# A change to a kernel

A Trainium2 kernel in raw Bass. Each change is traced through the code before it is run; then its result is given, and at the end why.

## The inputs

The reference program's inputs, by name, type and shape:

~~~text
x: float32 [1250, 768]
src: int32 [20000]
dst: int32 [20000]
L0_gnn_W1: float32 [768, 768]
L0_gnn_a_src1: float32 [8, 96]
L0_gnn_a_dst1: float32 [8, 96]
L0_gnn_b1: float32 [768]
L0_gnn_W2: float32 [768, 768]
L0_gnn_a_src2: float32 [1, 768]
L0_gnn_a_dst2: float32 [1, 768]
L0_gnn_b2: float32 [768]
L0_ffn_Wg: float32 [768, 4]
L0_ffn_bg: float32 [4]
L0_ffn_We: float32 [4, 768, 8]
L0_ffn_be: float32 [4, 8]
L0_ffn_W1: float32 [4, 8, 768, 384]
L0_ffn_b1: float32 [4, 8, 384]
L0_ffn_W2: float32 [4, 8, 384, 768]
L0_ffn_b2: float32 [4, 8, 768]
~~~

## The kernel

This version passes the check below. Parts that the changes do not touch are left out, as marked.

~~~python
import concourse.bass as bass
from concourse import mybir
from contextlib import ExitStack
F32 = mybir.dt.float32
F32R = mybir.dt.float32r
BF16 = mybir.dt.bfloat16
I32 = mybir.dt.int32
I16 = mybir.dt.int16
F16 = mybir.dt.float16
U16 = mybir.dt.uint16
ALU = mybir.AluOpType
ACT = mybir.ActivationFunctionType
AX = mybir.AxisListType
P = 128
N = 1250
NT = -(-N // P)
NP = NT * P
TAIL = N - (NT - 1) * P
D = 768
KD = D // P
HALF = D // 2
EDGES = 20000
EP = -(-EDGES // (2 * P))
ET = 2 * EP
H1 = 8
# ... lines 26 to 44 left out
ROW = KD * HID
# ... lines 46 to 50 left out
LN_EPS = 1e-5
NOT_A_NEIGHBOUR = -1e30
PARTS = ((0, 512), (512, 512), (1024, 256))
# ... lines 54 to 57 left out
    return s.early[-1]
def node_features(nc, s, x, w1, edge_src, edge_dst, att1):
    with ExitStack() as ctx:
        def sb(name, shape, dt=F32):
            return ctx.enter_context(nc.sbuf_tensor(name, shape, dt))
        def sem(name):
            return semaphore(nc, s, name)
        xs = sb("xs", [P, NT, D])
        w1_raw = sb("w1_raw", [P, KD, D])
        w1_t = sb("w1_t", [P, KD, D])
# ... lines 68 to 78 stand in the diff
        dst_f = sb("dst_f", [P, ET])
        dst_hi = sb("dst_hi", [P, ET])
        tile_ids_i = sb("tile_ids_i", [P, 2], I32)
        tile_ids = sb("tile_ids", [P, 2])
        tile_rev = sb("tile_rev", [P, 2])
        block_i = sb("block_i", [P, NT], I32)
        block_lo = sb("block_lo", [P, NT])
        block_hi = sb("block_hi", [P, NT])
        tmax = sb("tmax", [P, 2])
        tmin = sb("tmin", [P, 2])
        hit = sb("hit", [P, 2, NT])
        ge = sb("ge", [P, 2, NT])
        span = sb("span", [P, 2, 2 * NT])
        span_col = sb("span_col", [2 * NT, 1])
        span_row = sb("span_row", [1, 2 * NT])
        span_fix = sb("span_fix", [1, 2 * NT])
        span_i = sb("span_i", [1, 2 * NT], I32)
# ... lines 96 to 117 stand in the diff
            @block.gpsimd
            def _(pool):
                pool.dma_start(att_col[:, :, :], att1).then_inc(a_in, 16)
                nc.gpsimd.memset(s.ident[:, :], 0.0).then_inc(id_done, 1)
# ... lines 122 to 127 stand in the diff
                                        channel_multiplier=1).then_inc(consts, 1)
                pool.wait_ge(a_in, 16)
                for a in range(2):
                    nc.gpsimd.affine_select(out=att_low[:, a], compare_op=ALU.is_ge, fill=0.0,
                                            in_=att_col[:, a].unsqueeze(2).broadcast_to([P, KD, H1]),
                                            base=0, pattern=[[P, KD], [-C1, H1]],
                                            channel_multiplier=1).then_inc(diag_low, 1)
                pool.wait_ge(diag_low, 2)
                for a in range(2):
# ... lines 137 to 142 stand in the diff
                def then(ins):
# ... lines 144 to 149 stand in the diff
                nc.vector.tensor_copy(s.src_f[:, :], edge_i[:, 0])
                then(nc.vector.tensor_copy(dst_f[:, :], edge_i[:, 1]))
                nc.vector.tensor_scalar(s.dst_neg[:, :], dst_f[:, :], -1.0, None, ALU.mult)
                nc.vector.tensor_scalar(dst_hi[:, :], dst_f[:, :], 0.0, 4.0 * NP, ALU.is_lt, ALU.mult)
                dve.wait_ge(consts, 4)
                nc.vector.tensor_copy(tile_ids[:, :], tile_ids_i[:, :])
                nc.vector.tensor_copy(block_lo[:, :], block_i[:, :])
                then(nc.vector.memset(span[:, :, :], 0.0))
                nc.vector.tensor_scalar(block_hi[:, :], block_lo[:, :], float(P - 1), None, ALU.add)
                nc.vector.tensor_scalar(tile_rev[:, :], tile_ids[:, :], -1.0, float(ET), ALU.mult, ALU.add)
# ... lines 160 to 165 stand in the diff
                nc.vector.tensor_reduce(tmax[0:rest, 1:2], ps_m[0:rest, P:2 * P], AX.X, ALU.max)
                nc.vector.tensor_reduce(tmin[:, 0:1], ps_m[:, 2 * P:3 * P], AX.X, ALU.min)
# ... lines 168 to 186 stand in the diff
                                             ALU.mult, ALU.add))
                then(nc.vector.tensor_scalar(span_fix[:, NT:2 * NT], span_row[:, 0:NT], -1.0, None, ALU.add))
                then(nc.vector.tensor_tensor(span_fix[:, 0:NT], span_fix[:, 0:NT], span_fix[:, NT:2 * NT],
# ... lines 190 to 254 stand in the diff
                    nc.tensor.transpose(ps_m[:, 2 * c * P:(2 * c + 1) * P], src[:, 0:P], s.ident[:, :])
# ... lines 256 to 268 stand in the diff
                        pe.wait_ge(w1t_kept, j - 1)
                    for k in range(KD):
# ... lines 271 to 306 stand in the diff
            return ctx.enter_context(nc.sbuf_tensor(name, shape, dt))
        def sem(name):
            return semaphore(nc, s, name)
        HOTS = 4
        al_src = sb("al_src", [P, H1, N])
        xt_hi = sb("xt_hi", [P, 2, KD, P], F32R)
        counts = sb("counts", [P, NP])
        mask = sb("mask", [P, NP], BF16)
        junk = sb("junk", [P, 2, NP], BF16)
        one_src = sb("one_src", [P, HOTS, 2, NP], BF16)
# ... lines 317 to 323 left out
        xhi_made, xlo_made, h_summed, h_kept = sem("xhi_made"), sem("xlo_made"), sem("h_summed"), sem("h_kept")
        src_made, away_made, dst_made, onehot_used = (sem("src_made"), sem("away_made"), sem("dst_made"),
                                                      sem("onehot_used"))
        counted, counts_kept, turned, turned_kept = sem("counted"), sem("counts_kept"), sem("turned"), sem("turned_kept")
        mask_made, maxed = sem("mask_made"), sem("maxed")
        mask_out = sem("mask_out")
        def edge_tiles(eng, t):
            first = eng.value_load(s.ranges[0:1, t:t + 1], min_val=0, max_val=EP - 1)
            end = eng.value_load(s.ranges[0:1, t + NT:t + NT + 1], min_val=1, max_val=EP)
            return eng.Fori(first, end)
        with nc.Block() as block:
            @block.sync
            def _(sp):
                sp.dma_start(al_src[:, :, :], s.al_dram.ap()[0:H1, 0:N].rearrange("(o h) n -> o h n", o=1)
                             .broadcast_to([P, H1, N])).then_inc(al_in, 16)
                for t in range(NT):
                    sp.wait_ge(mask_made, t + 1)
                    sp.dma_start(s.mask_dram.ap()[t], mask[:, :]).then_inc(mask_out, 16)
                sp.wait_ge(mask_out, 16 * NT)
            @block.gpsimd
            def _(pool):
                nc.gpsimd.memset(s.h_ext[:, :, :, C1:C1 + 1], 1.0).then_inc(ones_set, 1)
                pool.wait_ge(ones_set, 1)
            @block.scalar
            def _(act):
                made = act.alloc_register("made_act")
                act.reg_mov(made, 0)
                def split_x(t):
                    nc.scalar.activation(xt_hi[:, t % 2], s.x_t[:, t], ACT.Copy).then_inc(xhi_made, 1)
                def keep_turned(t):
                    act.wait_ge(turned, t + 1)
                    nc.scalar.activation(
                        s.count[:, 0:8, t * P:(t + 1) * P],
                        ps_t[:, 0:2, :].rearrange("p a (b n) -> p (a b) n", n=P), ACT.Copy)
                    nc.scalar.activation(
                        s.count[:, 8:NT, t * P:(t + 1) * P],
                        ps_t[:, 2, 0:2 * P].rearrange("p (b n) -> p b n", n=P), ACT.Copy).then_inc(turned_kept, 1)
                split_x(0)
                split_x(1)
                for t in range(NT):
                    with edge_tiles(act, t) as e:
                        m = act.snap(made)
                        act.wait_ge(onehot_used, m + 1)
                        for q in range(2):
                            last = nc.scalar.activation(away[:, m % 2, q, :], s.column[:, t * P:(t + 1) * P],
                                                        ACT.Abs, bias=s.dst_neg[:, bass.ds(2 * e + q, 1)])
# ... lines 370 to 380 left out
                    nc.scalar.activation(counts[:, 0:1024], ps_c[:, 0:2, :].rearrange("p a n -> p (a n)"), ACT.Copy)
                    nc.scalar.activation(counts[:, 1024:NP], ps_c[:, 2, 0:256], ACT.Copy).then_inc(counts_kept, 1)
                    act.wait_ge(h_summed, t + 1)
                    for half in range(2):
                        last = nc.scalar.activation(
                            s.h_ext[:, t, 4 * half:4 * half + 4, 0:C1],
                            ps_h[:, half, 0:HALF].rearrange("p (h c) -> p h c", c=C1), ACT.Copy)
# ... lines 388 to 392 left out
            def _(dve):
# ... lines 394 to 396 left out
                def one_hots(t):
                    with edge_tiles(dve, t) as e:
                        m = dve.snap(made)
                        dve.wait_ge(onehot_used, m + 1)
                        for q in range(2):
                            last = nc.vector.tensor_scalar(one_src[:, m % HOTS, q, :], s.column[:, :],
                                                           s.src_f[:, bass.ds(2 * e + q, 1)], None, ALU.is_equal)
                        last.then_inc(src_made, 1)
                        dve.reg_add(made, made, 1)
                def largest(t):
# ... lines 407 to 410 left out
                    nc.vector.tensor_scalar(mask[:, :], counts[:, :], 0.0, NOT_A_NEIGHBOUR,
                                            ALU.is_equal, ALU.mult).then_inc(mask_made, 1)
                    dve.wait_ge(al_in, 16)
                    dve.wait_ge(mask_made, t + 1)
                    for h in range(H1):
                        if t * H1 + h >= 2:
                            dve.wait_ge(maxed, t * H1 + h - 1)
                        nc.vector.tensor_tensor_reduce(
                            junk[:, h % 2, 0:N], mask[:, 0:N], al_src[:, h, :], 1.0,
                            2.0 * NOT_A_NEIGHBOUR, ALU.add, ALU.max, s.al_max[:, t, h:h + 1]).then_inc(maxed, 1)
                def rest_x(t):
                    dve.wait_ge(xhi_made, t + 1)
                    nc.vector.tensor_tensor(s.x_lo[:, t], s.x_t[:, t], xt_hi[:, t % 2].bitcast(F32),
                                            ALU.subtract).then_inc(xlo_made, 1)
# ... lines 425 to 432 left out
            def _(pe):
                pe.sem_inc(onehot_used, HOTS)
# ... lines 435 to 437 left out
                for t in range(NT):
                    if t:
                        pe.wait_ge(counts_kept, t)
                    for c, (at, width) in enumerate(PARTS):
                        nc.tensor.matmul(ps_c[:, c, 0:width], zeros[:, :], zeros[:, 0:1].broadcast_to([P, width]),
                                         start=True, stop=False)
                    with edge_tiles(pe, t) as e:
# ... lines 445 to 447 left out
                        for q in range(2):
                            for c, (at, width) in enumerate(PARTS):
                                last = nc.tensor.matmul(ps_c[:, c, 0:width], one_dst[:, m % HOTS, q, :],
                                                        one_src[:, m % HOTS, q, at:at + width],
# ... lines 452 to 454 left out
                    for c, (at, width) in enumerate(PARTS):
                        last = nc.tensor.matmul(ps_c[:, c, 0:width], zeros[:, :], zeros[:, 0:1].broadcast_to([P, width]),
# ... lines 457 to 461 left out
                    for half in range(2):
                        at = half * HALF
                        for k in range(KD):
                            hi, lo = xt_hi[:, t % 2, k, :], s.x_lo[:, t, k, :]
                            for n, (a, b) in enumerate(((hi, s.w1_hi), (hi, s.w1_lo), (lo, s.w1_hi))):
                                last = nc.tensor.matmul(ps_h[:, half, 0:HALF], a, b[:, k, at:at + HALF],
# ... lines 468 to 473 left out
                    for b in range(NT):
                        last = nc.tensor.transpose(ps_t[:, b // 4, (b % 4) * P:(b % 4 + 1) * P],
                                                   counts[:, b * P:(b + 1) * P], s.ident[:, :])
                    last.then_inc(turned, 1)
def attend_by_head(nc, s, bias1, w2, w2_t, att2):
    with ExitStack() as ctx:
        def sb(name, shape, dt=F32):
            return ctx.enter_context(nc.sbuf_tensor(name, shape, dt))
        def sem(name):
            return ctx.enter_context(nc.semaphore(name))
# ... lines 484 to 505 left out
        wa = sb("wa2", [C1, H1, 2])
# ... lines 507 to 510 left out
        ps_al = ctx.enter_context(nc.psum_tensor("ps_al2", [P, 512], F32))
# ... lines 512 to 521 left out
        cols_in, w2_in, wa_summed, wa_kept, pads_set = (sem("w2_cols_in"), sem("w2_in"), sem("wa2_summed"),
# ... lines 523 to 526 left out
        def over_heads(eng, head):
            head(0, 0, 0, first=True)
            with eng.Fori(0, H1 // 2 - 1) as i:
# ... lines 530 to 532 left out
        with nc.Block() as block:
            @block.sync
            def _(sp):
# ... lines 536 to 546 left out
                stored = [0]
                def store_g(h, u):
                    sp.wait_ge(elued, h + 3)
                    now = g_head[:, u, :].rearrange("p (t n) -> p t n", n=P)
                    for k in range(h * C1 // P, (h * C1 + C1 - 1) // P + 1):
                        a, b = max(h * C1, k * P), min(h * C1 + C1, k * P + P)
                        for first, end in (((0, 2), (2, NT)) if h == H1 - 1 else ((0, NT),)):
                            sp.dma_start(s.g[a - k * P:b - k * P, first:end, k, :],
                                         now[a - h * C1:b - h * C1, first:end, :]).then_inc(g_out, 16)
                            stored.append(stored[-1] + 16)
                    store_end[h] = stored[-1]
# ... lines 558 to 594 left out
            def _(pool):
                def stage_head(h, u):
                    nc.gpsimd.tensor_copy(h_head[:, u], s.h_ext[:, :, bass.ds(h, 1), :]
                                          .rearrange("p t o c -> p (t o) c")).then_inc(head_set, 1)
                def stage_terms(h, u):
                    nc.gpsimd.tensor_copy(wa_now[:, u, :].rearrange("p (c w) -> p c w", w=WIDE_AL)[:, :, 0:2],
                                          wa[:, bass.ds(h, 1), :].broadcast_to([C1, 3, 2])).then_inc(wa_set, 1)
# ... lines 602 to 604 left out
                pool.wait_ge(wa_kept, 1)
# ... lines 606 to 609 left out
                with pool.Fori(0, H1 // 2 - 1) as i:
# ... lines 611 to 617 left out
            def _(act):
                act.wait_ge(rel_turned, 1)
                for c, (at, width) in enumerate(PARTS):
                    act.wait_ge(rel_turned, c + 1)
                    nc.scalar.activation(rel_rows[:, at:at + width], ps_r[0:16, 0:width],
                                         ACT.Copy).then_inc(rel_kept, 1)
                act.sem_inc(out_kept, 2)
                act.wait_ge(bias_in, 32)
                def keep_out(h, u):
                    act.wait_ge(mixed, (h + 1) * NT + 2)
                    act.wait_ge(elued, h + 1)
                    nc.scalar.activation(out_t[:, u, 0:1024].rearrange("p (a n) -> p a n", a=2),
                                         ps_o[u][0:C1 + 1, 0:2, :], ACT.Copy)
                    nc.scalar.activation(out_t[:, u, 1024:N], ps_o[u][0:C1 + 1, 2, 0:WID[2]],
                                         ACT.Copy).then_inc(out_kept, 1)
                def exp_out(h, u):
                    act.wait_ge(scaled, h + 3)
                    act.wait_ge(elued, h + 2)
                    nc.scalar.activation(neg_t[:, 0:N], out_t[0:C1, u, 0:N], ACT.Exp,
                                         bias=bias_col[:, bass.ds(h, 1)]).then_inc(neg_exped, 1)
                def head(h, i, u, first=False, last=False):
                    for t in range(NT):
                        slot = (2 * u + t) % RINGX
                        act.wait_ge(scored, h * NT + t + 1)
                        nc.scalar.activation(score[:, slot, 0:N], score[:, slot, 0:N], ACT.Exp,
                                             bias=s.al_col[:, t, bass.ds(h, 1)]).then_inc(exped, 1)
                        if t == 2 and not first:
                            keep_out(h - 1, 1 - u)
                        if t == 4 and first:
                            act.wait_ge(wa_summed, 1)
                            nc.scalar.activation(wa[:, :, :], ps_r[0:C1, 0:2 * H1]
                                                 .rearrange("p (k a) -> p k a", a=2), ACT.Copy).then_inc(wa_kept, 1)
                    if not first:
                        exp_out(h - 1, 1 - u)
                def split_w2(k):
                    nc.scalar.activation(s.w2_hi[:, k, :], w2_raw[:, k, :], ACT.Copy).then_inc(hi_made, 1)
# ... lines 654 to 666 left out
            def _(dve):
                n = [0]
                def then(ins):
                    n[0] += 1
                    ins.then_inc(rel_made, 1)
                    dve.wait_ge(rel_made, n[0])
# ... lines 673 to 679 left out
                nc.vector.tensor_scalar(bend[:, :, :], src, SLOPE - 1.0, None, ALU.mult).then_inc(cols_made, 1)
                dve.wait_ge(cols_made, 1)
                dve.sem_inc(joined, RINGX)
                dve.sem_inc(scaled, 2)
                dve.sem_inc(elued, 2)
                def make_score(h, t, u):
                    slot = (2 * u + t) % RINGX
                    dve.wait_ge(joined, h * NT + t + 1)
                    nc.vector.scalar_tensor_tensor(score[:, slot, 0:N], flat[u][:, 0:N], bend[:, t, bass.ds(h, 1)],
                                                   steep[u][:, 0:N], ALU.add, ALU.max).then_inc(scored, 1)
                def invert_sums(h, u):
                    dve.wait_ge(z_in, 16 * h + 16)
                    nc.vector.tensor_scalar(z_rows[:, u, :], z_rows[:, u, :], 1e-16, None,
                                            ALU.add).then_inc(z_done, 1)
                    dve.wait_ge(z_done, 2 * h + 1)
                    nc.vector.reciprocal(z_rows[:, u, :], z_rows[:, u, :]).then_inc(z_done, 1)
                def scale_out(h, i, u):
                    dve.wait_ge(scale_in[u], 16 * i + 16)
                    nc.vector.tensor_tensor(out_t[0:C1, u, 0:N], out_t[0:C1, u, 0:N], scale_t[:, u, 0:N],
                                            ALU.mult).then_inc(scaled, 1)
                def elu(h, u):
                    dve.wait_ge(neg_exped, h + 1)
                    nc.vector.tensor_scalar(neg_t[:, 0:N], neg_t[:, 0:N], 1.0, -1.0, ALU.min,
                                            ALU.add).then_inc(neg_made, 1)
# ... lines 704 to 706 left out
                    nc.vector.scalar_tensor_tensor(g_head[:, u, :], out_t[0:C1, u, :], bias_col[:, bass.ds(h, 1)],
                                                   neg_t[:, :], ALU.add, ALU.max).then_inc(elued, 1)
                def head(h, i, u, first=False, last=False):
                    for t in range(NT):
# ... lines 711 to 719 left out
                        nc.vector.scalar_tensor_tensor(prob[:, t % 2, 0:N], score[:, slot, 0:N], 1.0,
                                                       s.count[:, t, 0:N], ALU.min,
                                                       ALU.mult).then_inc(joined, 1)
# ... lines 723 to 729 left out
                def split_w2(k):
                    dve.wait_ge(hi_made, k + 1)
                    nc.vector.tensor_tensor(s.w2_lo[:, k, :], w2_raw[:, k, :],
                                            s.w2_hi[:, k, :].bitcast(F32), ALU.subtract).then_inc(lo_made, 1)
# ... lines 734 to 746 left out
            def _(pe):
                pe.sem_inc(mixed, 2)
                pe.sem_inc(al_added, 2)
# ... lines 750 to 791 left out
def second_layer(nc, s):
    with ExitStack() as ctx:
        def sb(name, shape, dt=F32):
            return ctx.enter_context(nc.sbuf_tensor(name, shape, dt))
        def sem(name):
            return ctx.enter_context(nc.semaphore(name))
# ... lines 798 to 801 left out
        SPANS = ((0, EDGE), (EDGE, WIDE))
        UNITS = ([(0, t) for t in range(7)] + [(1, t) for t in range(4)]
# ... lines 804 to 825 left out
        al_turned, al_kept, al_spread, ones_set = (sem("al2_turned"), sem("al2_kept"), sem("al2_spread"),
# ... lines 827 to 833 left out
        with nc.Block() as block:
            @block.sync
            def _(sp):
                def load_count(n):
                    span, t = UNITS[n]
                    at, width = SPANS[span]
                    sp.dma_start(count[:, n % COUNTS, 0:width], s.count_dram.ap()[:, t, at:at + width]) \
                      .then_inc(count_in[n % COUNTS], 16)
                def spread_rows(span):
                    at, width = SPANS[span]
                    sp.wait_ge(rel_kept, (1, 3)[span])
                    sp.dma_start(s.rel_dram.ap()[0:2, at:at + width], s.rows[0:2, at:at + width]).then_inc(rel_out, 16)
                    sp.wait_ge(rel_out, 16 * span + 16)
                    if span:
                        sp.wait_ge(maxed, NT)
                    sp.dma_start(steep[span], s.rel_dram.ap()[0:1, at:at + width].broadcast_to([P, width])) \
                      .then_inc(rows_in[span], 16)
                    sp.dma_start(flat[span], s.rel_dram.ap()[1:2, at:at + width].broadcast_to([P, width])) \
                      .then_inc(rows_in[span], 16)
# ... lines 853 to 872 left out
            def _(act):
                def split_g(t):
# ... lines 875 to 877 left out
                    nc.scalar.activation(g_hi[:, t % 2], s.g[:, t], ACT.Copy).then_inc(ghi_made, 1)
                def keep_h(t):
                    act.wait_ge(summed, t + 1)
                    nc.scalar.activation(s.h2_hi[:, t, 0:D].rearrange("p (b d) -> p b d", b=2),
                                         ps[t % 2][:, :, 0:HALF], ACT.Copy).then_inc(h_hi, 1)
                    if t + 2 < NT:
                        split_g(t + 2)
                def exp(n):
                    span, t = UNITS[n]
# ... lines 887 to 891 left out
                nc.scalar.activation(s.al2_col[:, :, :], ps_c[:, 0:2 * NT].rearrange("p (t a) -> p t a", a=2),
                                     ACT.Copy).then_inc(al_kept, 1)
# ... lines 894 to 896 left out
                nc.scalar.activation(s.rows[0:2, 0:EDGE], ps_c[0:2, 0:EDGE], ACT.Copy).then_inc(rel_kept, 1)
                keep_h(1)
                keep_h(2)
                for c, (at, width) in enumerate(PARTS[1:]):
                    act.wait_ge(rel_turned, c + 2)
                    nc.scalar.activation(s.rows[0:2, at:at + width], ps_all[0:2, c, 0:width],
                                         ACT.Copy).then_inc(rel_kept, 1)
# ... lines 904 to 910 left out
            def _(dve):
                n = [0]
                def then(ins):
                    n[0] += 1
                    ins.then_inc(step, 1)
                    dve.wait_ge(step, n[0])
# ... lines 917 to 923 left out
                def relate(first, end):
                    dve.wait_ge(maxed, end)
# ... lines 926 to 932 left out
                    nc.vector.scalar_tensor_tensor(rel[:, now, 1], dst, SLOPE, top[:, 1, now], ALU.mult,
                                                   ALU.subtract).then_inc(rel_made, 1)
                    then(nc.vector.tensor_scalar(bend[:, now], src, SLOPE - 1.0, None, ALU.mult))
                def rest_g(t):
                    dve.wait_ge(ghi_made, t + 1)
                    nc.vector.tensor_tensor(g_lo[:, t % 2], s.g[:, t], g_hi[:, t % 2].bitcast(F32),
                                            ALU.subtract).then_inc(glo_made, 1)
                def rest_h(t):
                    dve.wait_ge(h_hi, t + 1)
                    nc.vector.tensor_tensor(s.h2_lo[:, t, 0:D].rearrange("p (b d) -> p b d", b=2),
                                            ps[t % 2][:, :, 0:HALF],
                                            s.h2_hi[:, t, 0:D].bitcast(F32).rearrange("p (b d) -> p b d", b=2),
                                            ALU.subtract).then_inc(h_lo, 1)
# ... lines 946 to 949 left out
                def make_score(n):
                    span, t = UNITS[n]
                    if n >= SCORES:
                        dve.wait_ge(made, n - SCORES + 1)
                    dve.wait_ge(rows_in[span], 32)
                    nc.vector.scalar_tensor_tensor(score[:, n % SCORES, 0:SPANS[span][1]], flat[span], bend[:, t:t + 1],
                                                   steep[span], ALU.add, ALU.max).then_inc(scored, 1)
                def make_prob(n):
                    span, t = UNITS[n]
                    at, width = SPANS[span]
# ... lines 960 to 964 left out
                    nc.vector.scalar_tensor_tensor(s.prob2[:, t, at:at + width], score[:, n % SCORES, 0:width], 1.0,
                                                   count[:, n % COUNTS, 0:width], ALU.min, ALU.mult).then_inc(made, 1)
# ... lines 967 to 971 left out
                dve.wait_ge(al_kept, 1)
# ... lines 973 to 993 left out
            def _(pe):
# ... lines 995 to 1007 left out
                for t in range(NT):
                    if t == 1:
                        pe.wait_ge(al_kept, 1)
# ... lines 1011 to 1042 left out
        last = nc.tensor.matmul(ps[:, 0:NT], s.one_row[:, t, :], s.token_now[:, t, :],
                                start=(t == 0), stop=(t == NT - 1))
# ... lines 1045 to 1050 left out
def mix_and_route(nc, s, x, bias2, wg, we, bg, be, w1, w2, b2, out):
    with ExitStack() as ctx:
        def sb(name, shape, dt=F32):
            return ctx.enter_context(nc.sbuf_tensor(name, shape, dt))
        def sem(name):
            return ctx.enter_context(nc.semaphore(name))
# ... lines 1057 to 1070 left out
        stats = sb("stats2", [P, 2, 2, 6])
        mv = sb("mv2", [P, 2, 2])
        veps = sb("veps2", [P, 2, 1])
        half_neg = sb("half_neg", [P, 1])
        rstd = sb("rstd2", [P, 2, 1])
# ... lines 1076 to 1081 left out
        before = sb("before", [P, EG, EG], BF16)
# ... lines 1083 to 1109 left out
        ps_x = ctx.enter_context(nc.psum_tensor("ps_xf", [P, 2, 512], F32))
# ... lines 1111 to 1118 left out
        x_in = [sem("q_xt_in0"), sem("q_xt_in1")]
        phi_made, plo_made, mixed, x_biased = sem("q_phi_made"), sem("q_plo_made"), sem("q_mixed2"), sem("q_x_biased")
        x2_made, step, var_made, rooted, xf_made = (sem("q_x2_made"), sem("f_step"), sem("q_var_made"),
# ... lines 1122 to 1131 left out
        consts, filled, casts = sem("f_consts"), sem("q_filled"), sem("f_casts")
# ... lines 1133 to 1135 left out
        with nc.Block() as block:
            @block.sync
            def _(sp):
                for u in range(2):
                    sp.dma_start(x_in_t[:, u, :], x[u * P:(u + 1) * P, :]).then_inc(x_in[u], 16)
# ... lines 1141 to 1156 left out
                for t in range(NT):
                    u = t % 2
                    sp.wait_ge(x2_made, t + 1)
                    if t + 2 < NT:
                        sp.dma_start(x_in_t[:, u, :], x[(t + 2) * P:(t + 3) * P, :]).then_inc(x_in[u], 16)
# ... lines 1162 to 1184 left out
            def _(pool):
# ... lines 1186 to 1188 left out
                nc.gpsimd.memset(half_neg[:, :], -0.5).then_inc(consts, 1)
                nc.gpsimd.memset(before[:, :, :], 1.0).then_inc(consts, 1)
                nc.gpsimd.memset(upper[:, :], 1.0).then_inc(consts, 1)
                pool.wait_ge(consts, 3)
                nc.gpsimd.affine_select(out=before[:, :, :], in_=before[:, :, :], compare_op=ALU.is_gt, fill=0.0,
                                        base=0, pattern=[[1, EG], [-1, EG]],
                                        channel_multiplier=0).then_inc(consts, 1)
                nc.gpsimd.affine_select(out=upper[:, :], in_=upper[:, :], compare_op=ALU.is_gt, fill=0.0,
                                        base=0, pattern=[[1, P]], channel_multiplier=-1).then_inc(consts, 1)
                pool.wait_ge(consts, 5)
                nc.gpsimd.affine_select(out=upper_far[:, :], in_=upper[:, :], compare_op=ALU.not_equal, fill=-float(FAR),
                                        base=0, pattern=[[-1, P]], channel_multiplier=1).then_inc(consts, 1)
                nc.gpsimd.memset(most[:, 0:G], float(KE)).then_inc(consts, 1)
                nc.gpsimd.memset(most[:, G:SETS], float(KG)).then_inc(consts, 1)
                nc.gpsimd.memset(ones_b[:, :], 1.0).then_inc(consts, 1)
                nc.gpsimd.memset(s.tile_at[:, :, E:EL], 0.0).then_inc(consts, 1)
                nc.gpsimd.memset(s.row_at[:, :, E:EL], 0.0).then_inc(consts, 1)
                nc.gpsimd.memset(s.starts[:, :], LISTED).then_inc(consts, 1)
                nc.gpsimd.memset(passed[:, 0, :], 0.0).then_inc(consts, 1)
                nc.gpsimd.iota(node_i[:, :], [[P, NT]], base=0, channel_multiplier=1).then_inc(consts, 1)
                nc.gpsimd.iota(lane_i[:, 0:1], [[1, 1]], base=NP + 1, channel_multiplier=1).then_inc(consts, 1)
                nc.gpsimd.iota(tile_i[:, :], [[1, NT]], base=-P, channel_multiplier=0).then_inc(consts, 1)
                nc.gpsimd.iota(level_i[:, :], [[P, NT]], base=0, channel_multiplier=0).then_inc(consts, 1)
                nc.gpsimd.iota(s.list_i[:, :], [[0, LIST]], base=NP, channel_multiplier=1).then_inc(consts, 1)
                def bias_x(t):
                    pool.wait_ge(x_in[t % 2], 16 * (t // 2) + 16)
# ... lines 1215 to 1299 left out
                def then(ins):
                    n[0] += 1
                    ins.then_inc(step, 1)
                    dve.wait_ge(step, n[0])
# ... lines 1304 to 1540 left out
    at = piece * PIECE
# ... lines 1542 to 1545 left out
    at = piece * PIECE
    eng.dma_start(s.raw2[:, bass.ds(e % WRING, 1), at:at + PIECE].rearrange("p o m -> p (o m)"),
                  w2[bass.ds(e * HID + piece * P, P), :]).then_inc(s.w2_in[piece], 16)
def run_experts(nc, s, w1, b1, w2, out):
    with ExitStack() as ctx:
        def sb(name, shape, dt=F32):
            return ctx.enter_context(nc.sbuf_tensor(name, shape, dt))
        def sem(name):
            return ctx.enter_context(nc.semaphore(name))
        raw1, raw2, b1_all = s.raw1, s.raw2, s.b1_all
        w1_hi, w1_lo = sb("e1_hi", [P, 2, ROW], F32R), sb("e1_lo", [P, 2, ROW], F32R)
# ... lines 1557 to 1566 left out
        ps_x = ctx.enter_context(nc.psum_tensor("ps_xt", [P, 2, 512], F32))
# ... lines 1568 to 1612 left out
        with nc.Block() as block:
# ... lines 1614 to 1861 left out
            def _(pe):
                def turn_x(k):
                    pe.wait_ge(gathered, 16 * k + 16)
                    for c in range(KD):
                        last = nc.tensor.transpose(ps_x[:, c // 3, (c % 3) * P:(c % 3 + 1) * P],
                                                   rows[:, c * P:(c + 1) * P], s.ident[:, :])
                    last.then_inc(turned, 1)
# ... lines 1869 to 1921 left out
def program(nc, x, edge_src, edge_dst, w1, att1, bias1, w2, w2_t, att2, bias2, wg, we, bg, be, ew1, eb1, ew2, eb2, out):
    s = Shared()
    s.early = []
    with ExitStack() as ctx:
        def sb(name, shape, dt=F32, where=ctx, side="left"):
            return where.enter_context(nc.sbuf_tensor(name, shape, dt, side=side))
        s.al_dram = nc.dram_tensor("al_dram", [2 * H1, NP], F32)
# ... lines 1929 to 1934 left out
        s.ident = sb("ident", [P, P])
# ... lines 1936 to 1946 left out
                s.x_t = sb("x_t", [P, NT, KD, P], where=inputs1)
                s.x_lo = nc.alloc_sbuf_tensor_at("x_lo", [P, NT, KD, P], F32R, offset=at)
                s.w1_hi = sb("w1_hi", [P, KD, D], F32R, where=inputs1)
                s.w1_lo = sb("w1_lo", [P, KD, D], F32R, where=inputs1)
# ... lines 1951 to 1984 left out
        s.w2_in = [ctx.enter_context(nc.semaphore(f"e_w2_in{piece}")) for piece in range(3)]
# ... lines 1986 to 2041 left out
~~~

## The check

Each version is built for the chip and then run in the instruction-level simulator with its race detector on. The run must end, and the outputs must be finite and agree with the reference within bounds. A version can fail by a data race, a semaphore race, a deadlock, NaN or inf, wrong values, a read of memory that it has not written, or a refusal by the build. The simulator fills memory that was never written with NaN and refuses most reads of bytes that still belong to an earlier tile.

## Change 1, to the kernel above

~~~diff
--- before.py
+++ after.py
@@ -68,11 +68,13 @@
         att_col = sb("att_col", [P, 2, KD])
         att_low = sb("att_low", [P, 2, KD, H1])
         att_diag = sb("att_diag", [P, KD, 2, H1])
+        wa_rows = sb("n_wa_rows", [2 * H1, D])
         wa = sb("wa", [P, KD, 2 * H1])
         stats = sb("stats", [P, NT, 2, 6])
         mv = sb("mv", [P, NT, 2])
         veps = sb("veps", [P, NT])
-        rstd = sb("rstd", [P, 4, NT])
+        rstd = sb("rstd", [P, NT])
+        half_neg = sb("n_half_neg", [P, NT])
         xn = sb("xn", [P, 2, D])
         al_rows = sb("al_rows", [2 * H1, NP])
         edge_i = sb("edge_i", [P, 2, ET], I32)
@@ -96,22 +98,28 @@
         ps_x = ctx.enter_context(nc.psum_tensor("ps_x", [P, 2, 2, 512], F32))
         ps_al = ctx.enter_context(nc.psum_tensor("ps_al", [P, 3, 512], F32))
         ps_m = ctx.enter_context(nc.psum_tensor("ps_m", [P, 512], F32))
-        x_in, w_in, e_in, a_in = sem("x_in"), sem("w_in"), sem("e_in"), sem("a_in")
-        consts, dve_step, act_step = sem("consts"), sem("dve_step"), sem("act_step")
+        x_in = [sem(f"x_in{q}") for q in range(NT // 2)]
+        w_in, e_in, a_in = sem("w_in"), sem("e_in"), sem("a_in")
+        consts, dve_step, roots = sem("consts"), sem("dve_step"), sem("roots")
         edge_step, ranged = sem("edge_step"), sem("ranged")
         pe_edges, pe_w1t, w1t_kept = sem("pe_edges"), sem("pe_w1t"), sem("w1t_kept")
         diag_low = sem("diag_low")
         diag, pe_wa, wa_kept = sem("diag"), sem("pe_wa"), sem("wa_kept")
-        sqrt_done, normed, pe_xt, xt_kept = sem("sqrt_done"), sem("normed"), sem("pe_xt"), sem("xt_kept")
-        pe_al, al_kept, pe_alc, stored = sem("pe_al"), sem("al_kept"), sem("pe_alc"), sem("stored")
+        var_made, rooted = sem("n_var_made"), sem("n_rooted")
+        normed, pe_xt, xt_kept = sem("normed"), sem("pe_xt"), sem("xt_kept")
+        pe_al, al_kept, pe_alc = sem("pe_al"), sem("al_kept"), sem("pe_alc")
+        stored = sem("stored")
         split_hi = sem("split_hi")
-        id_done, stat_done = sem("id_done"), sem("stat_done")
+        id_done = sem("id_done")
         with nc.Block() as block:
             @block.sync
             def _(sp):
                 sp.dma_start(edge_i[:, 0], edge_src).then_inc(e_in, 16)
                 sp.dma_start(edge_i[:, 1], edge_dst).then_inc(e_in, 16)
-                sp.dma_start(xs[:, :, :], x.rearrange("(t p) d -> p t d", p=P)).then_inc(x_in, 16)
+                for q in range(NT // 2):
+                    sp.dma_start(xs[:, 2 * q:2 * q + 2, :],
+                                 x[2 * q * P:2 * (q + 1) * P, :].rearrange("(t p) d -> p t d", p=P)) \
+                      .then_inc(x_in[q], 16)
                 sp.wait_ge(al_kept, 3)
                 sp.dma_start(s.al_dram.ap(), al_rows[:, :]).then_inc(stored, 16)
                 sp.wait_ge(stored, 16)
@@ -122,6 +130,7 @@
                 nc.gpsimd.iota(tile_ids_i[:, :], [[P, 2]], base=0, channel_multiplier=1).then_inc(consts, 1)
                 nc.gpsimd.iota(block_i[:, :], [[P, NT]], base=0, channel_multiplier=0).then_inc(consts, 1)
                 nc.gpsimd.iota(s.column[:, :], [[1, NP]], base=0, channel_multiplier=0).then_inc(consts, 1)
+                nc.gpsimd.memset(half_neg[:, :], -0.5).then_inc(roots, 1)
                 pool.wait_ge(id_done, 1)
                 nc.gpsimd.affine_select(out=s.ident[:, :], in_=s.ident[:, :], compare_op=ALU.not_equal,
                                         fill=1.0, base=0, pattern=[[-1, P]],
@@ -137,6 +146,9 @@
                     nc.gpsimd.affine_select(out=att_diag[:, :, a, :], in_=att_low[:, a], compare_op=ALU.is_ge,
                                             fill=0.0, base=C1 - 1, pattern=[[-P, KD], [C1, H1]],
                                             channel_multiplier=-1).then_inc(diag, 1)
+                pool.wait_ge(roots, 1)
+                pool.wait_ge(var_made, 1)
+                nc.gpsimd.tensor_tensor(rstd[:, :], veps[:, :], half_neg[:, :], ALU.pow).then_inc(rooted, 1)
             @block.vector
             def _(dve):
                 step = [0]
@@ -144,6 +156,12 @@
                     step[0] += 1
                     ins.then_inc(dve_step, 1)
                     dve.wait_ge(dve_step, step[0])
+                def take_stats(q):
+                    dve.wait_ge(x_in[q], 16)
+                    for t in (2 * q, 2 * q + 1):
+                        for half in range(2):
+                            last = nc.vector.bn_stats(stats[:, t, half, :], xs[:, t, half * HALF:(half + 1) * HALF])
+                    return last
                 nc.vector.memset(tmax[:, :], -1.0)
                 then(nc.vector.memset(tmin[:, :], 2.0 * NP))
                 dve.wait_ge(e_in, 32)
@@ -160,6 +178,7 @@
                 nc.vector.tensor_scalar(tile_ids[:, :], tile_ids[:, :], 1.0, None, ALU.add)
                 nc.vector.tensor_tensor(dst_hi[:, :], dst_hi[:, :], dst_f[:, :],
                                         ALU.add).then_inc(edge_step, 1)
+                take_stats(0)
                 dve.wait_ge(pe_edges, 1)
                 rest = ET - P
                 nc.vector.tensor_reduce(tmax[:, 0:1], ps_m[:, 0:P], AX.X, ALU.max)
@@ -168,19 +187,25 @@
                 then(nc.vector.tensor_reduce(tmin[0:rest, 1:2], ps_m[0:rest, 3 * P:4 * P], AX.X, ALU.min))
                 for c in range(2):
                     nc.vector.tensor_scalar(ge[:, c], block_lo[:, :], tmax[:, c:c + 1], None, ALU.is_le)
-                then(nc.vector.memset(veps[:, :], 0.0))
+                then(take_stats(1))
                 for c in range(2):
                     nc.vector.scalar_tensor_tensor(hit[:, c], block_hi[:, :], tmin[:, c:c + 1], ge[:, c],
                                                    ALU.is_ge, ALU.mult)
-                then(nc.vector.memset(veps[:, :], 0.0))
+                then(take_stats(2))
                 for c in range(2):
                     nc.vector.tensor_scalar(span[:, c, 0:NT], hit[:, c], tile_ids[:, c:c + 1], None, ALU.mult)
                     last = nc.vector.tensor_scalar(span[:, c, NT:2 * NT], hit[:, c], tile_rev[:, c:c + 1],
                                                    None, ALU.mult)
                 last.then_inc(edge_step, 1)
+                take_stats(3)
                 dve.wait_ge(pe_edges, 2)
                 nc.vector.tensor_reduce(span_col[:, :], ps_m[0:2 * NT, 0:2 * P], AX.X,
                                         ALU.max).then_inc(edge_step, 1)
+                then(take_stats(4))
+                for t in range(NT):
+                    last = nc.vector.bn_aggr(mv[:, t, :], stats[:, t, :, :].rearrange("p a b -> p (a b)"))
+                then(last)
+                nc.vector.tensor_scalar(veps[:, :], mv[:, :, 1], LN_EPS, None, ALU.add).then_inc(var_made, 1)
                 dve.wait_ge(pe_edges, 3)
                 then(nc.vector.tensor_scalar(span_row[:, :], ps_m[0:1, 0:2 * NT], 1.0, None, ALU.max))
                 then(nc.vector.tensor_scalar(span_fix[:, 0:NT], ps_m[0:1, NT:2 * NT], -1.0, float(ET),
@@ -190,65 +215,65 @@
                                              ALU.min))
                 nc.vector.tensor_copy(span_i[:, 0:NT], span_fix[:, 0:NT])
                 then(nc.vector.tensor_scalar(span_i[:, NT:2 * NT], span_row[:, 0:NT], 1.0, None, ALU.add))
-                nc.vector.tensor_scalar(s.ranges[:, :], span_i[:, :], 1, None, ALU.arith_shift_right)
-                for j in range(KD):
-                    dve.wait_ge(pe_w1t, j + 1)
-                    nc.vector.tensor_copy(w1_t[:, j, :].rearrange("p (b d) -> p b d", b=2),
-                                          ps_x[:, j % 2, :, 0:HALF]).then_inc(w1t_kept, 1)
-                dve.wait_ge(x_in, 16)
-                with dve.Fori(0, NT) as t:
-                    for half in range(2):
-                        nc.vector.bn_stats(stats[:, bass.ds(t, 1), half, :],
-                                           xs[:, bass.ds(t, 1), half * HALF:(half + 1) * HALF]).then_inc(stat_done, 1)
-                dve.wait_ge(stat_done, 2 * NT)
+                nc.vector.tensor_scalar(s.ranges[:, :], span_i[:, :], 1, None,
+                                        ALU.arith_shift_right).then_inc(edge_step, 1)
+                dve.wait_ge(rooted, 1)
                 for t in range(NT):
-                    last = nc.vector.bn_aggr(mv[:, t, :], stats[:, t, :, :].rearrange("p a b -> p (a b)"))
-                then(last)
-                nc.vector.tensor_scalar(veps[:, :], mv[:, :, 1], LN_EPS, None, ALU.add).then_inc(stat_done, 1)
-                dve.wait_ge(sqrt_done, 1)
-                then(nc.vector.reciprocal(rstd[:, 1], rstd[:, 0]))
-                then(nc.vector.tensor_tensor(rstd[:, 2], rstd[:, 1], rstd[:, 1], ALU.mult))
-                then(nc.vector.tensor_tensor(rstd[:, 2], rstd[:, 2], veps[:, :], ALU.mult))
-                then(nc.vector.tensor_scalar(rstd[:, 2], rstd[:, 2], -0.5, 1.5, ALU.mult, ALU.add))
-                then(nc.vector.tensor_tensor(rstd[:, 3], rstd[:, 1], rstd[:, 2], ALU.mult))
-                with dve.Fori(0, NT // 2) as i:
-                    for u in range(2):
-                        t = 2 * i + u
-                        dve.wait_ge(xt_kept, t + 1)
-                        nc.vector.tensor_scalar(xn[:, u, :], xs[:, bass.ds(t, 1), :].rearrange("p o d -> p (o d)"),
-                                                mv[:, bass.ds(t, 1), 0:1].rearrange("p o d -> p (o d)"),
-                                                rstd[:, 3, bass.ds(t, 1)], ALU.subtract, ALU.mult).then_inc(normed, 1)
-                dve.wait_ge(split_hi, KD)
-                for k in range(KD):
-                    nc.vector.tensor_tensor(s.w1_lo[:, k, :], w1_raw[:, k, :], s.w1_hi[:, k, :].bitcast(F32),
-                                            ALU.subtract)
+                    if t >= 2:
+                        dve.wait_ge(pe_xt, t - 1)
+                    nc.vector.tensor_scalar(xn[:, t % 2, :], xs[:, t, :], mv[:, t, 0:1], rstd[:, t:t + 1],
+                                            ALU.subtract, ALU.mult).then_inc(normed, 1)
+                    k = t - (NT - KD)
+                    if k >= 0:
+                        dve.wait_ge(split_hi, k + 1)
+                        nc.vector.tensor_tensor(s.w1_lo[:, k, :], w1_raw[:, k, :], s.w1_hi[:, k, :].bitcast(F32),
+                                                ALU.subtract)
                 dve.wait_ge(pe_alc, 1)
                 nc.vector.tensor_copy(s.al_col[:, :, :], ps_m[:, 0:NT * 16].rearrange("p (t c) -> p t c", c=16))
             @block.scalar
             def _(act):
+                def keep_al(c):
+                    at, width = PARTS[c]
+                    act.wait_ge(pe_al, c + 1)
+                    nc.scalar.activation(al_rows[:, at:at + width], ps_al[0:16, c, 0:width],
+                                         ACT.Copy).then_inc(al_kept, 1)
                 act.dma_start(w1_raw[:, :, :], w1.rearrange("(k p) c -> p k c", p=P)).then_inc(w_in, 16)
-                act.sem_inc(xt_kept, 2)
                 act.wait_ge(w_in, 16)
+                for j in range(KD):
+                    act.wait_ge(pe_w1t, j + 1)
+                    nc.scalar.activation(w1_t[:, j, :].rearrange("p (b d) -> p b d", b=2),
+                                         ps_x[:, j % 2, :, 0:HALF], ACT.Copy).then_inc(w1t_kept, 1)
                 for k in range(KD):
                     nc.scalar.activation(s.w1_hi[:, k, :], w1_raw[:, k, :], ACT.Copy).then_inc(split_hi, 1)
                 act.wait_ge(pe_wa, 1)
-                nc.scalar.activation(wa[:, :, :], ps_m[:, 0:KD * 16].rearrange("p (k c) -> p k c", c=16),
+                nc.scalar.activation(wa_rows[:, :].rearrange("p (b d) -> p b d", b=2), ps_al[0:16, 0:2, 0:HALF],
                                      ACT.Copy).then_inc(wa_kept, 1)
-                act.wait_ge(stat_done, 2 * NT + 1)
-                nc.scalar.activation(rstd[:, 0], veps[:, :], ACT.Sqrt).then_inc(sqrt_done, 1)
-                with act.Fori(0, NT // 2) as i:
-                    for u in range(2):
-                        t = 2 * i + u
-                        act.wait_ge(pe_xt, t + 1)
-                        nc.scalar.activation(
-                            s.x_t[:, bass.ds(t, 1), :, :].rearrange("p o (b k) n -> p (o b) (k n)", b=2),
-                            ps_x[:, u, :, 0:HALF], ACT.Copy).then_inc(xt_kept, 1)
-                for c, (at, width) in enumerate(PARTS):
-                    act.wait_ge(pe_al, c + 1)
-                    nc.scalar.activation(al_rows[:, at:at + width], ps_al[0:16, c, 0:width],
-                                         ACT.Copy).then_inc(al_kept, 1)
+                for t in range(NT):
+                    act.wait_ge(pe_xt, t + 1)
+                    nc.scalar.activation(s.x_t[:, t].rearrange("p (b k) n -> p b (k n)", b=2),
+                                         ps_x[:, t % 2, :, 0:HALF], ACT.Copy).then_inc(xt_kept, 1)
+                    if t == 0:
+                        act.wait_ge(pe_wa, 2)
+                        nc.scalar.activation(wa[:, :, :], ps_al[:, 2, 0:KD * 16].rearrange("p (k c) -> p k c", c=16),
+                                             ACT.Copy).then_inc(wa_kept, 1)
+                    if t in (5, NT - 1):
+                        keep_al(0 if t == 5 else 1)
+                keep_al(2)
             @block.tensor
             def _(pe):
+                def turn_x(t):
+                    pe.wait_ge(normed, t + 1)
+                    if t >= 2:
+                        pe.wait_ge(xt_kept, t - 1)
+                    for k in range(KD):
+                        last = nc.tensor.transpose(ps_x[:, t % 2, k // 3, (k % 3) * P:(k % 3 + 1) * P],
+                                                   xn[:, t % 2, k * P:(k + 1) * P], s.ident[:, :])
+                    last.then_inc(pe_xt, 1)
+                def turn_al(first, end):
+                    for t in range(first, end):
+                        last = nc.tensor.transpose(ps_m[:, t * 16:(t + 1) * 16], al_rows[:, t * P:(t + 1) * P],
+                                                   s.ident[0:16, 0:16])
+                    return last
                 pe.wait_ge(consts, 4)
                 pe.wait_ge(edge_step, 1)
                 for c, src in enumerate((dst_f, dst_hi)):
@@ -256,13 +281,6 @@
                     last = nc.tensor.transpose(ps_m[0:ET - P, (2 * c + 1) * P:(2 * c + 2) * P], src[:, P:ET],
                                                s.ident[:, :])
                 last.then_inc(pe_edges, 1)
-                pe.wait_ge(edge_step, 2)
-                for c in range(2):
-                    last = nc.tensor.transpose(ps_m[0:2 * NT, c * P:(c + 1) * P], span[:, c, :], s.ident[:, :])
-                last.then_inc(pe_edges, 1)
-                pe.wait_ge(edge_step, 3)
-                nc.tensor.transpose(ps_m[0:1, 0:2 * NT], span_col[:, :],
-                                    s.ident[0:2 * NT, 0:2 * NT]).then_inc(pe_edges, 1)
                 pe.wait_ge(w_in, 16)
                 for j in range(KD):
                     if j >= 2:
@@ -271,36 +289,46 @@
                         last = nc.tensor.transpose(ps_x[:, j % 2, k // 3, (k % 3) * P:(k % 3 + 1) * P],
                                                    w1_raw[:, k, j * P:(j + 1) * P], s.ident[:, :])
                     last.then_inc(pe_w1t, 1)
+                pe.wait_ge(edge_step, 2)
+                for c in range(2):
+                    last = nc.tensor.transpose(ps_m[0:2 * NT, c * P:(c + 1) * P], span[:, c, :], s.ident[:, :])
+                last.then_inc(pe_edges, 1)
                 pe.wait_ge(w1t_kept, KD)
                 pe.wait_ge(diag, 2)
-                for k in range(KD):
+                for half in range(2):
                     for j in range(KD):
-                        last = nc.tensor.matmul(ps_m[:, k * 16:(k + 1) * 16], w1_t[:, j, k * P:(k + 1) * P],
+                        last = nc.tensor.matmul(ps_al[0:16, half, 0:HALF],
                                                 att_diag[:, j, :, :].rearrange("p s h -> p (s h)"),
+                                                w1_t[:, j, half * HALF:(half + 1) * HALF],
                                                 start=(j == 0), stop=(j == KD - 1))
                 last.then_inc(pe_wa, 1)
-                with pe.Fori(0, NT // 2) as i:
-                    for u in range(2):
-                        t = 2 * i + u
-                        pe.wait_ge(normed, t + 1)
-                        pe.wait_ge(xt_kept, t + 1)
-                        for k in range(KD):
-                            last = nc.tensor.transpose(ps_x[:, u, k // 3, (k % 3) * P:(k % 3 + 1) * P],
-                                                       xn[:, u, k * P:(k + 1) * P], s.ident[:, :])
-                        last.then_inc(pe_xt, 1)
+                pe.wait_ge(edge_step, 3)
+                nc.tensor.transpose(ps_m[0:1, 0:2 * NT], span_col[:, :],
+                                    s.ident[0:2 * NT, 0:2 * NT]).then_inc(pe_edges, 1)
+                turn_x(0)
+                turn_x(1)
                 pe.wait_ge(wa_kept, 1)
-                pe.wait_ge(xt_kept, NT + 2)
-                for c, (at, width) in enumerate(PARTS):
+                for k in range(KD):
+                    last = nc.tensor.transpose(ps_al[:, 2, k * 16:(k + 1) * 16], wa_rows[:, k * P:(k + 1) * P],
+                                               s.ident[0:16, 0:16])
+                last.then_inc(pe_wa, 1)
+                for t in range(NT):
+                    if t + 2 < NT:
+                        turn_x(t + 2)
+                    pe.wait_ge(xt_kept, t + 1)
+                    pe.wait_ge(wa_kept, 2)
                     for k in range(KD):
-                        last = nc.tensor.matmul(ps_al[0:16, c, 0:width], wa[:, k, :],
-                                                s.x_t[:, at // P:(at + width) // P, k, :],
-                                                start=(k == 0), stop=(k == KD - 1))
-                    last.then_inc(pe_al, 1)
+                        last = nc.tensor.matmul(ps_al[0:16, t // 4, (t % 4) * P:(t % 4 + 1) * P], wa[:, k, :],
+                                                s.x_t[:, t, k, :], start=(k == 0), stop=(k == KD - 1))
+                    if t in (3, 7, NT - 1):
+                        last.then_inc(pe_al, 1)
+                pe.wait_ge(edge_step, 4)
+                pe.wait_ge(al_kept, 1)
+                turn_al(0, 4)
+                pe.wait_ge(al_kept, 2)
+                turn_al(4, 8)
                 pe.wait_ge(al_kept, 3)
-                for t in range(NT):
-                    last = nc.tensor.transpose(ps_m[:, t * 16:(t + 1) * 16], al_rows[:, t * P:(t + 1) * P],
-                                               s.ident[0:16, 0:16])
-                last.then_inc(pe_alc, 1)
+                turn_al(8, NT).then_inc(pe_alc, 1)
 def transform_and_count(nc, s):
     with ExitStack() as ctx:
         def sb(name, shape, dt=F32):
~~~

### Trace

1. Hunks in order.
- Buffers: adds `wa_rows` [16,768], `half_neg` [P,10]; `rstd` shrinks from [P,4,NT] to [P,NT].
- Semaphores: `x_in` becomes five; `roots`, `var_made`, `rooted` replace `act_step`, `sqrt_done`, `stat_done`. SP loads `xs` in five pieces.
- GpSimd: memset of `half_neg`; later `pow` into `rstd`.
- VectorE: `take_stats(q)` spread among the edge steps, replacing two `veps` memsets; aggregation earlier; w1_t copies and Newton steps removed; `xn` unrolled, with `w1_lo` moved into its loop; `edge_step` gets a fourth increment.
- ScalarE: w1_t copies, `wa_rows`, unrolled x_t, `wa`, `keep_al`.
- TensorE: w1 transposes before the span transposes; wa computed as rows in `ps_al` banks 0 and 1, turned in bank 2; `turn_x` two ahead; al matmul per tile; `turn_al` in three parts.

2. Loads. `range(NT // 2)` gives q=0..4, writing `xs[:, 2q:2q+2, :]` from 256 rows each. All ten tiles are covered, and `x` already had 1280 rows for the old rearrange. Each piece has its own semaphore, so `dve.wait_ge(x_in[q], 16)` can be met only by that DMA. The Trainium skill's DMA page warns about two transfers in flight sharing one semaphore; that does not occur here.

3. The removed memsets were waits in disguise: does `hit` still see a finished `ge`? `then(take_stats(1))` increments `dve_step` on the fourth bn_stats, issued after both `ge` writes on strict FIFO VectorE, and waits for it. `then(take_stats(2))` stands likewise between `hit` and its use in `span`. `take_stats` returns its last instruction, so each `then` attaches one increment. Closed.

4. Statistics. `take_stats(0)` and `take_stats(3)` have no `then` of their own. `then(take_stats(4))` waits on the last of twenty bn_stats before the first `bn_aggr`. Tiles 0..9 and both halves of 384 are filled. `then(last)` precedes the read of `mv[:, :, 1]`; the veps write increments `var_made`. All reads are ordered.

5. `rstd` on GpSimd. All three operands are [P,10] float32 in SBUF, so no PSUM rule is touched. `half_neg` is written by `memset(half_neg, -0.5).then_inc(roots, 1)`, read after `pool.wait_ge(roots, 1)`; `veps` after `var_made` 1. Is `pow` accepted there? The Trainium skill does not say; nothing printed contradicts it. veps is variance plus 1e-5, hence positive, and the exponent gives 1/sqrt, the meaning of the old result. VectorE waits `rooted` 1 before any `rstd[:, t:t+1]`. Were the constants disturbed? The memset raises `roots`, not `consts`; three iotas and the affine_select still make 4.

6. ps_m, one bank. TensorE transposes the edges after `edge_step` 1. VectorE reduces four times and waits on the last before building spans, so `edge_step` 2 implies all reads done. Span transposes follow, then `span_col` is reduced with `edge_step` 3; `pe.wait_ge(edge_step, 3)` precedes the one-row transpose, `pe_edges` 3. VectorE reads it in span_row and span_fix, both before the `ranges` write. Increment count: dst_hi 1, last span 2, span_col 3, ranges 4. `pe.wait_ge(edge_step, 4)` stands before `turn_al(0, 4)`, so nothing overwrites ps_m early. Closed.

7. w1 turning. TensorE j=0,1 go free; j=2 waits `w1t_kept` 1, j=5 waits 4. ScalarE copies `ps_x[:, j % 2]` after `pe_w1t` j+1. No VectorE step stands in that chain, so moving the copies opens no cycle. The two sides of ps_x are separate banks.

8. wa. Old: stationary w1_t block, moving att. New: stationary `att_diag[:, j]` [128,16], moving `w1_t[:, j, half*384:...]`, giving 16 rows by 384 in one bank, summed over the same c. j is inner, so each bank has one group open. `pe.wait_ge(w1t_kept, KD)` and `diag` 2 precede. ScalarE copies [16,2,384] to `wa_rows` after `pe_wa` 1. TensorE waits `wa_kept` 1, turns six [16,128] pieces into `ps_al[:, 2, k*16:...]`, 96 columns; ScalarE keeps them as `wa` [P,6,16] after `pe_wa` 2. The layout equals the old one.

9. The pipelined loop by hand.
- `turn_x(0)` and `turn_x(1)` wait only on `normed`; the last ps_x readers finished at `w1t_kept` 6, waited before. Closed.
- Loop t=0: `turn_x(2)` needs `normed` 3 and `xt_kept` 1. VectorE's xn for t=2 waits `pe_xt` 1, already given. ScalarE's first copy gives `xt_kept` 1, then waits `pe_wa` 2, issued by TensorE before this loop. No cycle.
- Loop t=3: `turn_x(5)` needs `xt_kept` 4; then `pe_al` 1. ScalarE at t=5 has given `xt_kept` 6 before waiting on `pe_al` 1.
- Loop t=7: `turn_x(9)` needs `xt_kept` 8, matmul 7 the same; `pe_al` 2. ScalarE at t=9 first waits `pe_xt` 10, from that `turn_x(9)`, gives `xt_kept` 10, then waits `pe_al` 2.
- t=8,9: matmuls need `xt_kept` 9 and 10; `pe_al` 3; `keep_al(2)`. All progress.

10. Bank sharing in `ps_al`. Does matmul t=0 overwrite wa rows in bank 0? `pe.wait_ge(wa_kept, 2)` follows the ScalarE read. Bank 2 at t=8 held turned wa, read before `wa_kept` 2. keep_al(0) reads bank 0 after t=3, when later matmuls go to banks 1 and 2; keep_al(1) reads bank 1 while only bank 2 is written. Does `start` at t=1 spoil t=0 in the same bank? The skill's PSUM page says first_mm clears bits, not data, and t=0's group is complete; no later matmul adds there.

11. xn and w1_lo. xn slot t%2 at t=2 waits `pe_xt` 1, at t=9 waits 8, the transposes of tile 7. Tiles 0 and 1 find fresh slots. k=t-4 covers 0..5, with `split_hi` k+1; ScalarE produces these before any x_t copy that depends on VectorE, so no cycle. `pe_xt` and `xt_kept` start from 0 everywhere; the removed `sem_inc(xt_kept, 2)` had served the old t+1 and NT+2 waits, all gone.

12. al tail. Columns 0..511 are read after `al_kept` 1, 512..1023 after 2, the remaining 256 after 3. SP's `al_kept` 3 wait still matches three increments. `pe_alc` is on the final transpose, after earlier ones in order.

13. Space. The net growth is about 3 KiB per partition (wa_rows 3072 bytes plus 40, minus 120). The full total and the placement offset `at` of `x_lo` stand in omitted lines. Semaphores grow by four net; the omitted total cannot be formed.

14. No fault was found. The riskiest new access is the al matmul into ps_al bank 0 and bank 2 after wa used them, closed by `pe.wait_ge(wa_kept, 2)`. What remains is the acceptance of `pow` on GpSimd and the space total. The forecast is a pass.

Verdict before the run: it passes the check (chance of passing: 85 in 100).

### Result

The version passed the check. It also gave the right result on a Trainium2 chip.

## Why change 1 passed

A near version read memory that it had not written, or went out of bounds:

~~~text
RuntimeError: Attempt to read data for sbuf tensor al_rows (id: 32) accessed memory that's potentially conflicting with
  - h_ext (line 1955, 
~~~

From that version to this one:

~~~diff
--- before.py
+++ after.py
@@ -109,5 +109,5 @@
         normed, pe_xt, xt_kept = sem("normed"), sem("pe_xt"), sem("xt_kept")
         pe_al, al_kept, pe_alc = sem("pe_al"), sem("al_kept"), sem("pe_alc")
-        s.al_stored = sem("al_stored")
+        stored = sem("stored")
         split_hi = sem("split_hi")
         id_done = sem("id_done")
@@ -122,5 +122,6 @@
                       .then_inc(x_in[q], 16)
                 sp.wait_ge(al_kept, 3)
-                sp.dma_start(s.al_dram.ap(), al_rows[:, :]).then_inc(s.al_stored, 16)
+                sp.dma_start(s.al_dram.ap(), al_rows[:, :]).then_inc(stored, 16)
+                sp.wait_ge(stored, 16)
             @block.gpsimd
             def _(pool):
@@ -362,5 +363,4 @@
             @block.sync
             def _(sp):
-                sp.wait_ge(s.al_stored, 16)
                 sp.dma_start(al_src[:, :, :], s.al_dram.ap()[0:H1, 0:N].rearrange("(o h) n -> o h n", o=1)
                              .broadcast_to([P, H1, N])).then_inc(al_in, 16)
~~~

The easiest place to break is the end of `al_rows`' life. The tile is allocated inside `node_features`' own `ExitStack`, and one of its last readers, beside TensorE's `turn_al`, is an asynchronous DMA, `sp.dma_start(s.al_dram.ap(), al_rows[:, :]).then_inc(stored, 16)`. The line that keeps it right is the next one, `sp.wait_ge(stored, 16)`: SP cannot finish its part of the block until the full count shows that the store has landed. By the DMA skill page, only the full 16 means that all data landed.

The near version dropped that wait, kept the semaphore as `s.al_stored`, and waited only in the next stage's SP block, before loading `al_src`. That still ordered the DRAM write before the DRAM read, but no longer held the bytes of `al_rows` until the store had read them. The message names a read of `al_rows` conflicting with `h_ext`, a tile that likely took over those bytes; the allocation of `h_ext` is not printed. The rule, from the check and the message, is that the simulator refuses most reads of a tile's bytes once they belong to another tile.

Inside the change, `pe.wait_ge(wa_kept, 2)` likewise guards the reuse of `ps_al`; no run without it is shown.

The trace in hindsight. The forecast was right. Steps 9 and 10, on the pipelined loop and the reuse of `ps_al`, carried it, and their counts hold on recounting. Step 12 noted SP's `al_kept` 3 wait but did not follow the store to `sp.wait_ge(stored, 16)`, the line the near version lacks, so the tile's lifetime went unexamined.

Step 13's "Semaphores grow by four net" holds on recounting: five `x_in`, `roots`, `var_made` and `rooted` make eight added, and `x_in`, `act_step`, `sqrt_done` and `stat_done` four removed, so four stands. 

The result settles the doubts over `pow` on GpSimd and space; step 13's total rested on left-out lines.

To carry over. When a change touches a store from a tile scoped to one stage, check that a wait on the store's full count stands before that tile's scope ends, not only before the next reader of the DRAM copy.
